# A change to a kernel

A Trainium2 kernel in raw Bass. Each change is traced through the code before it is run; then its result is given, and at the end why.

## The inputs

From the reference program:

~~~python
kernel_name = 'mk_sandwich_d1_jaxref_r4_70ec3f'
~~~

The reference program's inputs, by name, type and shape:

~~~text
L0_attn_x: float32 [4, 1024, 512]
L0_attn_qkv_w: float32 [16, 48]
L0_attn_conv_w0: float32 [8, 1, 3, 3]
L0_attn_conv_b0: float32 [8]
L0_attn_conv_w1: float32 [8, 1, 3, 3]
L0_attn_conv_b1: float32 [8]
L0_attn_proj_w: float32 [16, 16]
L0_attn_proj_b: float32 [16]
L0_attn_ln_w: float32 [16]
L0_attn_ln_b: float32 [16]
L0_ffn_w_gate: int8 [512, 2048]
L0_ffn_w_up: int8 [512, 2048]
L0_ffn_w_down: int8 [2048, 512]
L0_ffn_s_gate: float32 [2048]
L0_ffn_s_up: float32 [2048]
L0_ffn_s_down: float32 [512]
~~~

## The kernel

This version passes the check below. Parts that the changes do not touch are left out, as marked.

~~~python
from contextlib import ExitStack
import concourse.bass as bass
from concourse import mybir
P = 128
B, H, W = 4, 1024, 512
C = 16
HB = C // 2
WIN = 8
INTER = 2048
EPS = 1e-5
ROWS = 512
TILES = B * H // ROWS
NCH = ROWS // (4 * WIN)
EDGE = W // 2
SLICES = 2
NQ = ROWS // P
KB = W // P
MB = INTER // P
QKVL = 4 * P
XSCALE = 2.0 ** 10
SOFTMAX_SCALE = HB ** -0.5
F32 = mybir.dt.float32
F16 = mybir.dt.float16
I8 = mybir.dt.int8
I32 = mybir.dt.int32
ALU = mybir.AluOpType
ACT = mybir.ActivationFunctionType
AX = mybir.AxisListType
UNITS = 4
FIRST_CONSTS = 3
LATER = 9
CASTS = 3 * KB
SETUP_POOL = 4
LAG = 3
SPLITS = 4
ATT_LINKS = 20
def sandwich_kernel(nc, x, qkv_w, conv_w0, conv_b0, conv_w1, conv_b1, proj_w, proj_b, ln_w, ln_b,
                    w_gate, w_up, w_down, s_gate, s_up, s_down, scratch, out):
    with ExitStack() as ctx:
        def sb(name, shape, dt=F32):
            return ctx.enter_context(nc.sbuf_tensor(name, shape, dt))
        def pb(name, shape=(P, 512), dt=F32):
            return ctx.enter_context(nc.psum_tensor(name, list(shape), dt))
        def sem(name):
            return ctx.enter_context(nc.semaphore(name))
        wg = sb("wg", [P, KB, INTER], F16)
        wu = sb("wu", [P, KB, INTER], F16)
        wd = sb("wd", [P, MB, W], F16)
        wqkvl = sb("wqkvl", [P, 4, WIN, C])
        wprev = sb("wprev", [P, WIN, HB])
        wnext = sb("wnext", [P, WIN, HB])
        wproj = sb("wproj", [P, P])
        ident = sb("ident", [P, P])
        pair = sb("pair", [P, P])
        bproj = sb("bproj", [P, C])
        lnw = sb("lnw", [P, C])
        lnb = sb("lnb", [P, C])
        neghalf = sb("neghalf", [P, WIN])
        eps1 = sb("eps1", [P, WIN])
        epsx = sb("epsx", [P, NQ])
        epsc = sb("epsc", [P, 1])
        sgate = sb("sgate", [P, MB])
        sup = sb("sup", [P, MB])
        sdown = sb("sdown", [P, W])
        cbc = sb("cbc", [C, 1])
        pbias = sb("pbias", [P, C])
        msum = sb("msum", [P, 2])
        sprod = sb("sprod", [P, MB])
        top = sb("top", [P, 8])
        ones = sb("ones", [1, P])
        tokens = sb("tokens", [P, WIN + 2])
        xb = sb("xb", [P, WIN, EDGE])
        bst = sb("bst", [P, WIN, 6])
        mv = sb("mv", [P, WIN, 2])
        dmean = sb("dmean", [P, WIN])
        ln1 = sb("ln1", [P, 4, WIN])
        xt = sb("xt", [P, WIN, P])
        qkvl = sb("qkvl", [P, SLICES, WIN, QKVL])
        xl = sb("xl", [P, SLICES, WIN, P])
        prod = sb("prod", [P, 2, 4 * WIN * WIN * HB])
        sum4 = sb("sum4", [P, 2, 1024])
        probs = sb("probs", [P, 2, WIN, WIN, WIN])
        smax = sb("smax", [P, 2, WIN * WIN])
        ssum = sb("ssum", [P, 2 * WIN * WIN])
        attn = sb("attn", [P, 2, WIN, WIN, HB])
        catt = sb("catt", [P, 2, 4, P])
        cent = sb("cent", [P, WIN, WIN, C])
        csq = catt[:].rearrange("p u h (t c) -> p (u h) t c", c=C)
        cvar = sb("cvar", [P, WIN * WIN])
        crs = sb("crs", [P, WIN * WIN])
        ratt = sb("ratt", [P, WIN, C, C])
        early = ratt[:].rearrange("p h c t -> p (h c t)")
        wsm = early[0:C, 0:3 * C]
        wvt = early[0:C, 3 * C:6 * C].rearrange("p (f c) -> p f c", f=3)
        filt = early[0:C, P:P + 2 * HB * 9].rearrange("p (b n) -> p b n", b=2)
        pws = early[0:C, 3 * P:3 * P + C]
        cbr = early[0:C, 4 * P:5 * P]
        spread = early[0:C, 5 * P:6 * P]
        tapped = early[:, 6 * P:7 * P].rearrange("p (s t c) -> p s t c", s=2, t=WIN)
        o1 = sb("o1", [P, NQ, W])
        xr = sb("xr", [P, NQ, W])
        x1 = sb("x1", [P, NQ, W])
        fst = sb("fst", [P, NQ, 6])
        fmv = sb("fmv", [P, 3, NQ, 2])
        frs = sb("frs", [P, 3, 2, NQ])
        yst = sb("yst", [P, NQ, 6])
        xhi = sb("xhi", [P, KB, ROWS], F16)
        xlo = sb("xlo", [P, KB, ROWS], F16)
        gact = sb("gact", [P, 2, ROWS])
        fuse = sb("fuse", [P, 2, ROWS])
        fhi = sb("fhi", [P, SPLITS, ROWS], F16)
        flo = sb("flo", [P, SPLITS, ROWS], F16)
        y = o1
        ps_gate = pb("ps_gate")
        ps_up = pb("ps_up")
        ps_acc = [pb(f"ps_acc{q}") for q in range(NQ)]
        ps_t = pb("ps_t")
        ps_q = pb("ps_q")
        s_const = sem("s_const")
        s_const2 = sem("s_const2")
        s_wload = [sem("s_wload_g"), sem("s_wload_u"), sem("s_wload_d")]
        rows_spread = sem("rows_spread")
        tokens_done = sem("tokens_done")
        blocks_done = sem("blocks_done")
        wvt_done = sem("wvt_done")
        pws_done = sem("pws_done")
        cb_done = sem("cb_done")
        setup_dve = sem("setup_dve")
        bias_done = sem("bias_done")
        top_part = sem("top_part")
        top_row = sem("top_row")
        top_pow2 = sem("top_pow2")
        top_all = sem("top_all")
        scales_set = sem("scales_set")
        lnw_done = sem("lnw_done")
        pool_zero = sem("pool_zero")
        setup_pool = sem("setup_pool")
        w_cast = sem("w_cast")
        t_read = sem("t_read")
        q_read = sem("q_read")
        s_xb = sem("s_xb")
        ln1_chain = sem("ln1_chain")
        ln1_stats = sem("ln1_stats")
        ln1_pair = sem("ln1_pair")
        ln1_var = sem("ln1_var")
        ln1_pool = sem("ln1_pool")
        ln1_rs = sem("ln1_rs")
        xn_done = sem("xn_done")
        xt_tr = sem("xt_tr")
        qkv_done = sem("qkv_done")
        xl_done = sem("xl_done")
        att_chain = sem("att_chain")
        prod_done = sem("prod_done")
        half_done = sem("half_done")
        sub_done = sem("sub_done")
        exp_done = sem("exp_done")
        cat_done = sem("cat_done")
        cat_tr = sem("cat_tr")
        proj_done = sem("proj_done")
        sq_done = sem("sq_done")
        cvar_done = sem("cvar_done")
        crs_chain = sem("crs_chain")
        lnw_chain = sem("lnw_chain")
        crs_done = sem("crs_done")
        cn_done = sem("cn_done")
        ratt_done = sem("ratt_done")
        s_ratt = sem("s_ratt")
        s_o1 = sem("s_o1")
        s_xr = sem("s_xr")
        f_chain = sem("f_chain")
        f_stats = sem("f_stats")
        f_pool = sem("f_pool")
        f_rs = sem("f_rs")
        xr_sum = sem("xr_sum")
        fx_done = sem("fx_done")
        fx_tr = sem("fx_tr")
        xhi_done = sem("xhi_done")
        gate_done = sem("gate_done")
        up_done = sem("up_done")
        silu_done = sem("silu_done")
        fuse_done = sem("fuse_done")
        fhi_done = sem("fhi_done")
        flo_done = sem("flo_done")
        down_done = sem("down_done")
        y_chain = sem("y_chain")
        acc_read = sem("acc_read")
        y_stats = sem("y_stats")
        y_pool = sem("y_pool")
        y_rs = sem("y_rs")
        y_norm = sem("y_norm")
        y_sum = sem("y_sum")
        x1_done = sem("x1_done")
        s_out = sem("s_out")
        x_att = x.rearrange("b (s k h a) (e w) -> (b s) h k (a e) w", s=2, k=NCH, h=WIN, a=4, e=2)
        x_ffn = x.rearrange("b (hi lo s k g) n -> b s hi lo k (g n)", hi=2, lo=HB, s=2, g=2)
        out_ffn = out.rearrange("b (hi lo s k g) n -> b s hi lo k (g n)", hi=2, lo=HB, s=2, g=2)
        r_store = scratch.rearrange("t h (c k) (p w) -> t (k p) (h c) w", c=C, w=C)
        r_load = scratch.rearrange("t h (hi r) n -> t hi r h n", hi=2)
        def bank(i):
            return ps_q if i % 2 == 0 else ps_t
        def bank_read(i):
            return q_read if i % 2 == 0 else t_read
        def need(eng, s, value):
            if not (isinstance(value, int) and value <= 0):
                eng.wait_ge(s, value)
        def uses_of(step):
            if step[0] in ("xt_transpose", "cat_transpose"):
                return 1, 0
            if step[0] == "ln1_fin":
                return 0, 1
            if step[0] in ("qkv", "proj", "fx_transpose"):
                return (0, 1) if step[2] % 2 == 0 else (1, 0)
            return 0, 0
        def uses(steps):
            return [sum(uses_of(s)[i] for s in steps) for i in (0, 1)]
        def attention_steps(ahead):
            p, a, b, c = (1, 0), (1, 1), (2, 0), (2, 1)
            plan = [
                (1, ("qk", a, 0)), (3, ("cat_transpose", p, 0)), (4, ("cat_transpose", p, 1)), (5, ("ln1_stats", 2)),
                (6, ("proj", p, 0)), (6, ("proj", p, 1)), (7, ("qk", a, 1)), (8, ("ln1_fin", 2)),
                (9, ("square", p, 0)), (9, ("square", p, 1)), (10, ("qk", a, 2)), (10, ("ln1_apply", 2, 0)),
                (11, ("cent_var", p)), (11, ("ln1_apply", 2, 1)), (12, ("cent_std", p)), (12, ("qk", a, 3)),
                (13, ("softmax", a, 0)), (14, ("xt_transpose", b, 0)), (14, ("softmax", a, 1)), (14, ("exp", a, 0)),
                (15, ("xt_transpose", b, 1)), (15, ("cent_out", p)),
                (15, ("exp", a, 1)), (16, ("qkv", b, 0)), (16, ("pv", a, 0)), (17, ("qkv", b, 1)),
                (17, ("qkv", b, 2)), (18, ("pv", a, 1)), (18, ("qkv", b, 3)), (19, ("qkv", b, 4)), (20, ("pv", a, 2)),
                (20, ("qkv", b, 5)), (21, ("pv", a, 3)), (21, ("qkv", b, 6)), (22, ("qkv", b, 7)),
                (23, ("pv_sum", a, 2)), (23, ("pv_sum", a, 3)), (23, ("attn_out", a)), (24, ("load_xr", 1)),
                (25, ("qk", b, 0)), (26, ("cat_transpose", a, 0)), (26, ("cat_transpose", a, 1)), (26, ("qk", b, 1)),
                (27, ("qk", b, 2)), (28, ("proj", a, 0)), (27, ("token_bias", b)), (28, ("proj", a, 1)),
                (29, ("square", a, 0)), (29, ("square", a, 1)), (29, ("cent_var", a)), (29, ("xt_transpose", c, 0)),
                (30, ("cent_std", a)), (30, ("xt_transpose", c, 1)), (30, ("qk", b, 3)), (30, ("softmax", b, 0)),
                (31, ("cent_out", a)), (31, ("att_store", 1)), (32, ("qkv", c, 0)), (32, ("exp", b, 0)),
                (33, ("softmax", b, 1)), (33, ("qkv", c, 1)), (34, ("qkv", c, 2)), (35, ("exp", b, 1)),
                (35, ("pv", b, 0)), (35, ("qkv", c, 3)), (36, ("pv", b, 1)), (36, ("qkv", c, 4)),
                (37, ("qkv", c, 5)), (38, ("pv", b, 2)), (38, ("qkv", c, 6)), (39, ("qkv", c, 7)),
                (40, ("ffn_norm1", 1)), (41, ("norm1_add", 1)), (42, ("ffn_norm2", 1)), (42, ("token_bias", c)),
                (42, ("load_xb", 3)), (44, ("pv", b, 3)), (45, ("norm2_apply", 1))]
            if not ahead:
                plan = [(slot + 2 if slot >= 40 else slot, s) for slot, s in plan]
            return [(slot, s) for slot, s in plan if ahead or s[1] not in (2, 3, b, c)]
        def body_steps(first_half=True, ahead=True, before=True):
            plan = attention_steps(ahead) if first_half else []
            if not before:
                p = (1, 0)
                plan = [(0, ("pv", p, 2)), (1, ("pv", p, 3)), (2, ("pv_sum", p, 2)), (3, ("pv_sum", p, 3)),
                        (3, ("attn_out", p))] \
                    + [(max(slot, 5), step) for slot, step in plan]
            else:
                plan = [(0, ("attn_out", (1, 0)))] * first_half \
                    + [(2, ("finish", -1)), (8, ("finish_apply", -1)), (15, ("finish_add", -1, 0)),
                       (17, ("finish_add", -1, 1))] + plan
            plan.append((20, ("keep_x1", 0)))
            steps = []
            for m in range(MB):
                for i, part in enumerate(("gate", "up", "down")):
                    if part != "down":
                        steps.append((part, 0, m))
                    elif m >= LAG:
                        steps.append((part, 0, m - LAG))
                    if part == "down":
                        steps.append(("fuse", 0, m))
                    steps += [s for slot, s in plan if slot == 3 * m + i]
                    if m >= 1 and part != "down":
                        steps.append(("fuse_hi" if part == "gate" else "fuse_lo", 0, m - 1))
            fx = [("fx_transpose", 1, k) for k in range(KB)] if first_half else [None] * KB
            sums = [("pv_sum", (2, 0), u) for u in (2, 3)] if first_half and ahead else [None] * 2
            steps += [fx[0], ("down", 0, MB - 3), ("fuse_hi", 0, MB - 1), ("fuse_lo", 0, MB - 1), sums[0], fx[1],
                      ("down", 0, MB - 2), sums[1], fx[2], fx[3], ("down", 0, MB - 1)]
            return [s for s in steps if s]
        START = [("load_xb", 0), ("ln1_stats", 0), ("blocks", 0), ("ln1_fin", 0), ("scales", 0), ("ln1_apply", 0, 0), ("ln1_apply", 0, 1)] \
            + [("xt_transpose", (0, 0), u) for u in range(2)] \
            + [("qkv", (0, 0), h) for h in range(4)] + [("qk", (0, 0), 0)] \
            + [("qkv", (0, 0), h) for h in range(4, 8)] + [("token_bias", (0, 0))] \
            + [("qk", (0, 0), 1), ("qk", (0, 0), 2), ("qk", (0, 0), 3)] \
            + [("xt_transpose", (0, 1), u) for u in range(2)] + [("qkv", (0, 1), h) for h in range(2)] \
            + [("softmax", (0, 0), 0), ("exp", (0, 0), 0), ("softmax", (0, 0), 1), ("exp", (0, 0), 1)] + [("qkv", (0, 1), h) for h in range(2, 8)] \
            + [("token_bias", (0, 1)), ("load_xb", 1), ("pv", (0, 0), 0), ("cast", 0, 0), ("pv", (0, 0), 1), ("cast", 0, 1)] \
            + [("pv", (0, 0), 2), ("cast", 0, 2), ("pv", (0, 0), 3), ("pv_sum", (0, 0), 2), ("pv_sum", (0, 0), 3),
               ("attn_out", (0, 0)), ("cast", 0, 3)]
        p, a, b, c = (0, 0), (0, 1), (1, 0), (1, 1)
        BEFORE = [("qk", a, 0), ("cat_transpose", p, 0), ("cat_transpose", p, 1), ("ln1_stats", 1), ("proj", p, 0),
                  ("qk", a, 1), ("proj", p, 1), ("ln1_fin", 1), ("square", p, 0), ("square", p, 1), ("qk", a, 2),
                  ("cent_var", p), ("ln1_apply", 1, 0), ("cent_std", p), ("ln1_apply", 1, 1), ("xt_transpose", b, 0),
                  ("qk", a, 3), ("xt_transpose", b, 1), ("softmax", a, 0), ("exp", a, 0), ("cent_out", p), ("softmax", a, 1),
                  ("qkv", b, 0), ("exp", a, 1),
                  ("qkv", b, 1), ("pv", a, 0), ("qkv", b, 2), ("qkv", b, 3), ("cast", 0, 4), ("pv", a, 1),
                  ("qkv", b, 4), ("qkv", b, 5), ("cast", 0, 5), ("pv", a, 2), ("qkv", b, 6), ("qkv", b, 7),
                  ("cast", 0, 6), ("pv", a, 3), ("cast", 0, 7), ("pv_sum", a, 2), ("pv_sum", a, 3), ("attn_out", a), ("token_bias", b), ("load_xr", 0),
                  ("cast", 0, 8), ("qk", b, 0),
                  ("cat_transpose", a, 0), ("cat_transpose", a, 1), ("proj", a, 0), ("proj", a, 1), ("qk", b, 1),
                  ("square", a, 0), ("square", a, 1), ("cent_var", a), ("cent_std", a), ("qk", b, 2), ("cast", 0, 9),
                  ("cent_out", a), ("cast", 0, 10), ("cast", 0, 11), ("att_store", 0), ("xt_transpose", c, 0),
                  ("xt_transpose", c, 1), ("qk", b, 3), ("softmax", b, 0), ("exp", b, 0),
                  ("softmax", b, 1)] \
            + [("qkv", c, h) for h in range(2)] + [("exp", b, 1)] + [("qkv", c, h) for h in range(2, 8)] \
            + [("token_bias", c), ("load_xb", 2), ("pv", b, 0), ("ffn_norm1", 0), ("norm1_add", 0), ("ffn_norm2", 0),
               ("pv", b, 1), ("norm2_apply", 0)] + [("fx_transpose", 0, k) for k in range(KB)]
        FIRST = body_steps(before=False)
        MIDDLE = body_steps()
        LAST2 = body_steps(ahead=False)
        LAST1 = body_steps(first_half=False) + [("finish", 0), ("finish_apply", 0), ("finish_add", 0, 0), ("finish_add", 0, 1)]
        def walk(eng, todo):
            used = [0, 0]
            def run(steps, tile):
                for name, where, *rest in steps:
                    u = uses_of((name, where, *rest))
                    if name in todo:
                        at = tile + where if isinstance(where, int) else (tile + where[0], where[1])
                        skip = isinstance(tile, int) and name == "load_xb" and tile + where >= TILES
                        if not skip:
                            todo[name](at, *rest, used[0], used[1])
                    used[0] += u[0]
                    used[1] += u[1]
            run(START, 0)
            run(BEFORE, 0)
            run(FIRST, 0)
            n, before = uses(MIDDLE), list(used)
            with eng.Fori(1, TILES - 3) as t:
                used[:] = [before[i] + n[i] * (t - 1) for i in (0, 1)]
                run(MIDDLE, t)
            used[:] = [before[i] + n[i] * (TILES - 4) for i in (0, 1)]
            run(MIDDLE, TILES - 3)
            run(LAST2, TILES - 2)
            run(LAST1, TILES - 1)
        block = ctx.enter_context(nc.Block())
        @block.sync
        def _(sp):
            def load_xb(t, *_):
                need(sp, xt_tr, 4 * t)
                need(sp, xl_done, 4 * t)
                for h in range(WIN):
                    src = x_att[t, h] if isinstance(t, int) else x_att[bass.ds(t, 1), h].rearrange("o k p w -> (o k) p w")
                    sp.dma_start(xb[:, h, :], src).then_inc(s_xb, 16)
            def load_xr(t, *_):
                need(sp, x1_done, t)
                if isinstance(t, int) and t == 0:
                    sp.wait_ge(w_cast, 2 * KB)
                for hi in range(2):
                    if isinstance(t, int):
                        src = x_ffn[t // 2, t % 2, hi]
                    else:
                        src = x_ffn[bass.ds(t // 2, 1), bass.ds(t % 2, 1), hi].rearrange("b s lo k n -> (b s lo) k n")
                    dst = xr[:, 2 * hi:2 * hi + 2, :].rearrange("p q n -> p (q n)")
                    sp.dma_start(dst, src).then_inc(s_xr, 16)
            def att_store(t, *_):
                if isinstance(t, int) and t == 0:
                    sp.wait_ge(w_cast, CASTS)
                need(sp, s_out, 32 * (t - 1))
                need(sp, ratt_done, 2 * t + 2)
                dst = r_store[t] if isinstance(t, int) else r_store[bass.ds(t, 1)].rearrange("o p s w -> (o p) s w")
                sp.dma_start(dst, ratt[:].rearrange("p h c w -> p (h c) w")).then_inc(s_ratt, 16)
                for hi in range(2):
                    if hi == 0:
                        sp.wait_ge(s_ratt, 16 * t + 16)
                    elif isinstance(t, int) and t == 1:
                        sp.wait_ge(fx_tr, KB)
                    src = r_load[t, hi] if isinstance(t, int) else r_load[bass.ds(t, 1), hi].rearrange("o r h n -> (o r) h n")
                    dst = o1[:, 2 * hi:2 * hi + 2, :].rearrange("p g (h n) -> p (g h) n", n=P)
                    sp.dma_start(dst, src).then_inc(s_o1, 16)
            def finish_add(t, hi, *_):
                sp.wait_ge(y_sum, NQ * t + 2 * hi + 2)
                if isinstance(t, int):
                    dst = out_ffn[t // 2, t % 2, hi]
                else:
                    dst = out_ffn[bass.ds(t // 2, 1), bass.ds(t % 2, 1), hi].rearrange("b s lo k n -> (b s lo) k n")
                sp.dma_start(dst, y[:, 2 * hi:2 * hi + 2, :].rearrange("p q n -> p (q n)")).then_inc(s_out, 16)
            load_xb(0)
            sp.wait_ge(s_const2, 16 * LATER)
            for staged, w, loaded in zip((x1, xr, o1), (w_gate, w_up, w_down), s_wload):
                rows = w.shape[0] // P
                sp.dma_start(staged[:].rearrange("p q n -> p (q n)").bitcast(I32).rearrange("p (k n) -> p k n", k=rows),
                             w.rearrange("(k p) n -> p k n", p=P)).then_inc(loaded, 16)
            def load_later(t, *_):
                if not (isinstance(t, int) and t == 0):
                    load_xb(t)
            walk(sp, {"load_xb": load_later, "load_xr": load_xr, "att_store": att_store, "finish_add": finish_add})
            sp.wait_ge(s_out, 32 * TILES)
            sp.wait_ge(s_ratt, 16 * TILES)
        @block.tensor
        def _(pe):
            def ln1_fin(t, ut, uq):
                if isinstance(t, int) and t == 0:
                    pe.wait_ge(blocks_done, 1)
                pe.wait_ge(ln1_stats, t + 1)
                need(pe, q_read, uq)
                nc.tensor.matmul(ps_q[:, 0:2 * WIN], pair[:], mv[:].rearrange("p h s -> p (h s)"),
                                 start=True, stop=True).then_inc(ln1_pair, 1)
            def xt_transpose(at, u, ut, uq):
                t, g = at
                pe.wait_ge(xn_done, 2 * t + u + 1)
                need(pe, t_read, ut)
                for i in range(4):
                    mm = nc.tensor.transpose(ps_t[:, P * i:P * i + P], xb[:, 4 * u + i, P * g:P * g + P], ident[:])
                mm.then_inc(xt_tr, 1)
            def qkv(at, h, ut, uq):
                need(pe, bank_read(h), uq if h % 2 == 0 else ut)
                if h == 0:
                    pe.wait_ge(t_read, ut)
                mm = nc.tensor.matmul(bank(h)[:], xt[:, h, :], wqkvl[:].rearrange("p g t c -> p (g t c)"),
                                      start=True, stop=False, skip_group_check=True)
                down = bank(h)[:, 3 * P:4 * P].rearrange("p (t c) -> p t c", t=WIN)[:, :, HB:C]
                if h >= 1:
                    mm = nc.tensor.matmul(down, xt[:, h - 1, :], wprev[:], start=False, stop=(h == WIN - 1),
                                          skip_group_check=True)
                if h + 1 < WIN:
                    mm = nc.tensor.matmul(down, xt[:, h + 1, :], wnext[:], start=False, stop=True,
                                          skip_group_check=True)
                mm.then_inc(qkv_done, 1)
            def cat_transpose(at, u, ut, uq):
                t, g = at
                pe.wait_ge(cat_done, 2 * t + g + 1)
                need(pe, t_read, ut)
                for i in range(4):
                    mm = nc.tensor.transpose(ps_t[:, P * i:P * i + P], qkvl[:, g, 4 * u + i, 3 * P:4 * P], ident[:])
                mm.then_inc(cat_tr, 1)
            def proj(at, u, ut, uq):
                if isinstance(at[0], int) and at == (0, 0):
                    pe.wait_ge(scales_set, 1)
                pe.wait_ge(t_read, ut)
                if u == 0:
                    need(pe, q_read, uq)
                for i in range(4):
                    mm = nc.tensor.matmul(bank(u)[:, P * i:P * i + P], catt[:, u, i, :], wproj[:], start=True, stop=True)
                mm.then_inc(proj_done, 1)
            def fx_transpose(t, k, ut, uq):
                pe.wait_ge(fx_done, NQ * t + NQ)
                need(pe, bank_read(k), uq if k % 2 == 0 else ut)
                for q in range(NQ):
                    mm = nc.tensor.transpose(bank(k)[:, P * q:P * q + P], o1[:, q, P * k:P * k + P], ident[:])
                mm.then_inc(fx_tr, 1)
            def gate_or_up(ps, w, done):
                for k in range(KB):
                    for part, xs in enumerate((xhi, xlo)):
                        mm = nc.tensor.matmul(ps[:], w[:, k, :], xs[:, k, :], start=(k == 0 and part == 0),
                                              stop=(k == KB - 1 and part == 1))
                mm.then_inc(done, 1)
            def gate(t, m, ut, uq):
                if m == 0:
                    pe.wait_ge(t_read, ut)
                    pe.wait_ge(q_read, uq)
                need(pe, silu_done, MB * t + m)
                gate_or_up(ps_gate, wg[:, :, P * m:P * m + P], gate_done)
            def up(t, m, ut, uq):
                need(pe, fuse_done, MB * t + m)
                gate_or_up(ps_up, wu[:, :, P * m:P * m + P], up_done)
            def down(t, m, ut, uq):
                pe.wait_ge(flo_done, MB * t + m + 1)
                if m == 0:
                    need(pe, acc_read, NQ * t)
                for part, f in enumerate((fhi, flo)):
                    for q in range(NQ):
                        mm = nc.tensor.matmul(ps_acc[q][:], f[:, m % SPLITS, P * q:P * q + P], wd[:, m, :],
                                              start=(m == 0 and part == 0), stop=(m == MB - 1 and part == 1))
                mm.then_inc(down_done, 1)
            def blocks(t, ut, uq):
                pe.wait_ge(wvt_done, 3)
                nc.tensor.matmul(ps_acc[0][:, 0:3 * C], spread, wsm, start=True, stop=True)
                nc.tensor.matmul(ps_acc[0][:, 3 * C:6 * C], spread, wvt.rearrange("p f c -> p (f c)"),
                                 start=True, stop=True).then_inc(rows_spread, 1)
            def scales(t, ut, uq):
                pe.wait_ge(pws_done, 1)
                nc.tensor.matmul(ps_acc[1][:, 0:C], spread, pws, start=True, stop=True).then_inc(rows_spread, 1)
                pe.wait_ge(cb_done, 1)
                nc.tensor.matmul(ps_up[:, 0:C], cbr, pws, start=True, stop=True).then_inc(bias_done, 1)
                pe.wait_ge(top_part, 1)
                nc.tensor.transpose(ps_gate[0:1, 0:P], top[:, 0:1], ident[:]).then_inc(top_row, 1)
                pe.wait_ge(top_pow2, 1)
                nc.tensor.matmul(ps_acc[2][:, 0:1], ones[:], top[0:1, 2:3], start=True, stop=True).then_inc(top_all, 1)
            pe.wait_ge(setup_pool, SETUP_POOL)
            todo = {"ln1_fin": ln1_fin, "xt_transpose": xt_transpose, "qkv": qkv, "cat_transpose": cat_transpose,
                    "proj": proj, "fx_transpose": fx_transpose, "gate": gate, "up": up, "down": down,
                    "blocks": blocks, "scales": scales}
            def first_gate(t, m, ut, uq):
                if isinstance(t, int) and t == 0 and m == 0:
                    pe.wait_ge(w_cast, CASTS)
                    pe.wait_ge(scales_set, 1)
                gate(t, m, ut, uq)
# ... lines 479 to 481 left out
        def _(act):
            def ln1_apply(t, u, ut, uq):
                if u == 0:
                    act.wait_ge(ln1_rs, t + 1)
                for h in range(4 * u, 4 * u + 4):
                    a = nc.scalar.activation(xb[:, h, :], xb[:, h, :], ACT.Identity, bias=ln1[:, 3, h:h + 1],
                                             scale=ln1[:, 2, h:h + 1])
                a.then_inc(xn_done, 1)
            def xt_transpose(at, u, ut, uq):
                t, g = at
                act.wait_ge(xt_tr, 4 * t + 2 * g + u + 1)
                nc.scalar.activation(xt[:, 4 * u:4 * u + 4, :].rearrange("p h r -> p (h r)"), ps_t[:],
                                     ACT.Copy).then_inc(t_read, 1)
            def qkv(at, h, ut, uq):
                t, g = at
                act.wait_ge(qkv_done, WIN * (2 * t + g) + h + 1)
                if h == 0:
                    need(act, cat_tr, 2 * (2 * t + g) - 2)
                nc.scalar.activation(qkvl[:, g, h, :], bank(h)[:], ACT.Copy).then_inc(bank_read(h), 1)
            def exp(at, br, ut, uq):
                act.wait_ge(sub_done, 2 * (2 * at[0] + at[1]) + br + 1)
                pr = probs[:, br].rearrange("p w i j -> p (w i j)")
                nc.scalar.activation(pr, pr, ACT.Exp, scale=SOFTMAX_SCALE).then_inc(exp_done, 1)
            def cat_transpose(at, u, ut, uq):
                t, g = at
                act.wait_ge(cat_tr, 2 * (2 * t + g) + u + 1)
                need(act, cvar_done, 2 * t + g)
                nc.scalar.activation(catt[:, u].rearrange("p h r -> p (h r)"), ps_t[:], ACT.Copy).then_inc(t_read, 1)
            def square(at, u, ut, uq):
                act.wait_ge(bank_read(u), uq if u == 0 else ut)
                part = slice(4 * u, 4 * u + 4)
                nc.scalar.activation(csq[:, part].rearrange("p h t c -> p (h t c)"),
                                     cent[:, part].rearrange("p h t c -> p (h t c)"), ACT.Square).then_inc(sq_done, 1)
            def norm2_apply(t, ut, uq):
                act.wait_ge(f_rs, 2 * t + 2)
                for q in range(NQ):
                    nc.scalar.activation(o1[:, q, :], xr[:, q, :], ACT.Identity, bias=frs[:, 1, 1, q:q + 1],
                                         scale=frs[:, 1, 0, q:q + 1]).then_inc(fx_done, 1)
            def fx_transpose(t, k, ut, uq):
                act.wait_ge(fx_tr, KB * t + k + 1)
                nc.scalar.activation(xhi[:, k, :], bank(k)[:], ACT.Copy).then_inc(xhi_done, 1)
            def cent_std(at, ut, uq):
                n = 2 * at[0] + at[1]
                act.wait_ge(cvar_done, n + 1)
                need(act, cn_done, n)
                nc.scalar.activation(crs[:], cvar[:], ACT.Sqrt, bias=epsc[:]).then_inc(crs_done, 1)
            def cast(t, i, ut, uq):
                w, k = i // KB, i % KB
                if k == 0:
                    act.wait_ge(s_wload[w], 16)
                part = slice(k * INTER, k * INTER + INTER)
                staged = (x1, xr, o1)[w][:].rearrange("p q n -> p (q n)").bitcast(I8)
                dst = (wg[:].rearrange("p k n -> p (k n)"), wu[:].rearrange("p k n -> p (k n)"),
                       wd[:].rearrange("p m n -> p (m n)"))[w]
                nc.scalar.activation(dst[:, part], staged[:, part], ACT.Copy).then_inc(w_cast, 1)
            def gate(t, m, ut, uq):
                if isinstance(t, int) and t == 0 and m == 0:
                    act.wait_ge(scales_set, 1)
                act.wait_ge(gate_done, MB * t + m + 1)
                need(act, fuse_done, MB * t + m - 1)
                nc.scalar.activation(gact[:, m % 2, :], ps_gate[:], ACT.Silu,
                                     scale=sgate[:, m:m + 1]).then_inc(silu_done, 1)
            def fuse_hi(t, m, ut, uq):
                act.wait_ge(fuse_done, MB * t + m + 1)
                need(act, down_done, MB * t + m + 1 - SPLITS)
                nc.scalar.activation(fhi[:, m % SPLITS, :], fuse[:, m % 2, :], ACT.Copy).then_inc(fhi_done, 1)
            def finish_apply(t, ut, uq):
                act.wait_ge(y_rs, t + 1)
                for q in range(NQ):
                    nc.scalar.activation(y[:, q, :], y[:, q, :], ACT.Identity, bias=frs[:, 2, 1, q:q + 1],
                                         scale=frs[:, 2, 0, q:q + 1]).then_inc(y_norm, 1)
            def keep_x1(t, ut, uq):
                need(act, y_sum, NQ * t)
                if isinstance(t, int) and t == 0:
                    act.wait_ge(w_cast, CASTS)
                for q in range(NQ):
                    a = nc.scalar.activation(x1[:, q, :], xr[:, q, :], ACT.Identity, bias=frs[:, 0, 1, q:q + 1])
                a.then_inc(x1_done, 1)
# ... lines 560 to 571 left out
            for dst, src in ((sgate, s_gate), (sup, s_up)):
                act.dma_start(dst[:], src.rearrange("(m p) -> p m", p=P),
                              allow_slow_non_contiguous=True).then_inc(s_const2, 16)
            walk(act, {"ln1_apply": ln1_apply, "xt_transpose": xt_transpose, "qkv": qkv, "exp": exp,
                       "cat_transpose": cat_transpose, "square": square, "cent_std": cent_std,
                       "norm2_apply": norm2_apply, "fx_transpose": fx_transpose,
                       "gate": gate, "fuse_hi": fuse_hi, "finish_apply": finish_apply, "keep_x1": keep_x1,
                       "cast": cast})
        @block.gpsimd
        def _(pool):
            def inv_std(rs, nb, var, negmean, eps, chain, base, done, early=False):
                n = rs.shape[1]
                nc.gpsimd.tensor_tensor(rs, var, eps[:, 0:n], ALU.add).then_inc(chain, 1)
                pool.wait_ge(chain, base + 1)
                nc.gpsimd.tensor_tensor(rs, rs, neghalf[:, 0:n], ALU.pow).then_inc(chain, 1)
                pool.wait_ge(chain, base + 2)
                nc.gpsimd.tensor_tensor(nb, negmean, rs, ALU.mult).then_inc(done, 1)
            def ln1_fin(t, ut, uq):
                pool.wait_ge(ln1_var, t + 1)
                pool.wait_ge(q_read, uq + 1)
                inv_std(ln1[:, 2, :], ln1[:, 3, :], ln1[:, 0, :], ln1[:, 1, :], eps1, ln1_pool, 2 * t, ln1_rs)
            def token_bias(at, ut, uq):
                t, g = at
                pool.wait_ge(xn_done, 2 * t + 2)
                need(pool, ratt_done, 2 * t + g - 1)
                src = xb[:, :, P * g:P * g + P].rearrange("p h (t c) -> p h t c", c=C)
                dst = xl[:, g].rearrange("p h (t c) -> p (h t) c", c=C)
                nc.gpsimd.tensor_tensor(xl[:, g].rearrange("p h (t c) -> p h t c", c=C), src,
                                        lnb[:, None, None, :].broadcast_to([P, WIN, WIN, C]),
                                        ALU.add).then_inc(xl_done, 2)
            def halve(n, u, stage):
                pool.wait_ge(prod_done, 2 * UNITS * n + UNITS * stage + u + 1)
                return prod[:, u % 2, :], sum4[:, u % 2, :]
            def sum4_free(n, u, stage):
                links = [2, 4, 7, 9, 13, 15, 17, 19]
                i = UNITS * stage + u - 2
                need(pool, att_chain, ATT_LINKS * n + links[i] if i >= 0 else ATT_LINKS * (n - 1) + links[i])
            def qk(at, u, ut, uq):
                t, g = at
                n = 2 * t + g
                src, dst = halve(n, u, 0)
                sum4_free(n, u, 0)
                s = src.rearrange("p (s c) -> p s c", c=HB)
                nc.gpsimd.tensor_tensor(dst.rearrange("p (s c) -> p s c", c=4), s[:, :, 0:4], s[:, :, 4:8],
                                        ALU.add).then_inc(half_done, 1)
            def pv(at, u, ut, uq):
                t, g = at
                n = 2 * t + g
                src, dst = halve(n, u, 1)
                sum4_free(n, u, 1)
                s = src.rearrange("p (w jc) -> p w jc", jc=WIN * HB)
                nc.gpsimd.tensor_tensor(dst.rearrange("p (w jc) -> p w jc", jc=4 * HB), s[:, :, 0:4 * HB],
                                        s[:, :, 4 * HB:], ALU.add).then_inc(half_done, 1)
            def attn_add(at, ut, uq):
                t, g = at
                pool.wait_ge(att_chain, ATT_LINKS * (2 * t + g) + 20)
                cat = qkvl[:, g, :, 3 * P:4 * P].rearrange("p h (t c) -> p h t c", c=C)
                nc.gpsimd.tensor_tensor(cat[:, :, :, 0:HB], cat[:, :, :, 0:HB], attn[:, 0], ALU.add)
                cat1 = cat[:, :, :, HB:C].rearrange("p h t c -> p t h c")
                nc.gpsimd.tensor_tensor(cat1, cat1, attn[:, 1], ALU.add).then_inc(cat_done, 1)
            def cent_out(at, ut, uq):
                t, g = at
                n = 2 * t + g
# ... lines 635 to 645 left out
            def ffn_norm1(t, ut, uq):
                pool.wait_ge(f_stats, 2 * t + 1)
                need(pool, x1_done, t)
                inv_std(frs[:, 0, 0, :], frs[:, 0, 1, :], fmv[:, 0, :, 1], fmv[:, 0, :, 0], eps1, f_pool, 4 * t, f_rs)
            def ffn_norm2(t, ut, uq):
                pool.wait_ge(f_stats, 2 * t + 2)
                inv_std(frs[:, 1, 0, :], frs[:, 1, 1, :], fmv[:, 1, :, 1], fmv[:, 1, :, 0], epsx, f_pool, 4 * t + 2,
                        f_rs)
            def finish(t, ut, uq):
                pool.wait_ge(y_stats, t + 1)
                inv_std(frs[:, 2, 0, :], frs[:, 2, 1, :], fmv[:, 2, :, 1], fmv[:, 2, :, 0], eps1, y_pool, 2 * t, y_rs)
            def finish_add(t, u, ut, uq):
                pool.wait_ge(x1_done, t + 1)
                for q in range(2 * u, 2 * u + 2):
                    pool.wait_ge(y_norm, NQ * t + q + 1)
                    nc.gpsimd.tensor_tensor(y[:, q, :], y[:, q, :], x1[:, q, :], ALU.add).then_inc(y_sum, 1)
            def fuse_lo(t, m, ut, uq):
                pool.wait_ge(fhi_done, MB * t + m + 1)
                need(pool, down_done, MB * t + m + 1 - SPLITS)
                nc.gpsimd.tensor_tensor(flo[:, m % SPLITS, :], fuse[:, m % 2, :], fhi[:, m % SPLITS, :],
                                        ALU.subtract).then_inc(flo_done, 1)
# ... lines 667 to 686 left out
            def token_bias_first(at, ut, uq):
                if isinstance(at[0], int) and at == (0, 0):
                    pool.wait_ge(s_const2, 16 * LATER)
                token_bias(at, ut, uq)
            def cent_out_first(at, ut, uq):
                if isinstance(at[0], int) and at == (0, 0):
                    pool.wait_ge(lnw_done, 1)
                cent_out(at, ut, uq)
            walk(pool, {"ln1_fin": ln1_fin, "token_bias": token_bias_first, "qk": qk, "pv": pv, "attn_out": attn_add,
                        "cent_out": cent_out_first, "ffn_norm1": ffn_norm1,
                        "ffn_norm2": ffn_norm2, "finish": finish, "finish_add": finish_add, "fuse_lo": fuse_lo})
        @block.vector
        def _(dve):
            def mean_var(st, n, mean, var, chain, base, done, sign, scale=1.0):
                dve.wait_ge(chain, base + 1)
                nc.vector.tensor_tensor(mean, st[:, :, 1], st[:, :, 4], ALU.add)
                nc.vector.tensor_tensor(st[:, :, 0], st[:, :, 1], st[:, :, 4], ALU.subtract)
                nc.vector.tensor_tensor(st[:, :, 3], st[:, :, 2], st[:, :, 5], ALU.add).then_inc(chain, 1)
                dve.wait_ge(chain, base + 2)
                nc.vector.tensor_scalar(mean, mean, 0.5 * sign, None, ALU.mult)
                nc.vector.scalar_tensor_tensor(st[:, :, 0], st[:, :, 0], 0.25 * scale, st[:, :, 0], ALU.mult,
                                               ALU.mult).then_inc(chain, 1)
                dve.wait_ge(chain, base + 3)
                nc.vector.scalar_tensor_tensor(var, st[:, :, 3], scale / n, st[:, :, 0], ALU.mult,
                                               ALU.add).then_inc(done, 1)
            def ln1_stats_(t, ut, uq):
                dve.wait_ge(s_xb, 128 * t + 128)
                for h in range(WIN):
                    a = nc.vector.bn_stats(bst[:, h, :], xb[:, h, :])
                a.then_inc(ln1_chain, 1)
                mean_var(bst, EDGE, mv[:, :, 0], mv[:, :, 1], ln1_chain, 5 * t, ln1_stats, 1.0)
            def ln1_fin(t, ut, uq):
                dve.wait_ge(ln1_pair, t + 1)
                avg = ps_q[:, 0:2 * WIN].rearrange("p (h s) -> p h s", s=2)
                nc.vector.tensor_tensor(dmean[:], mv[:, :, 0], avg[:, :, 0], ALU.subtract).then_inc(ln1_chain, 1)
                dve.wait_ge(ln1_chain, 5 * t + 4)
                nc.vector.tensor_tensor(dmean[:], dmean[:], dmean[:], ALU.mult).then_inc(ln1_chain, 1)
                dve.wait_ge(ln1_chain, 5 * t + 5)
                nc.vector.tensor_tensor(ln1[:, 0, :], dmean[:], avg[:, :, 1], ALU.add).then_inc(ln1_var, 1)
                nc.vector.tensor_scalar(ln1[:, 1, :], avg[:, :, 0], -1.0, None, ALU.mult).then_inc(q_read, 1)
            def window(g, part, br, w):
                v = qkvl[:, g, :, P * part:P * part + P].rearrange("p h (t c) -> p h t c", c=C)
                return v[:, w, :, 0:HB] if br == 0 else v[:, :, w, HB:C]
            def products(at, u, stage, left, right):
                t, g = at
                n = 2 * t + g
                need(dve, half_done, 2 * UNITS * n + UNITS * stage + u - 1)
                for i in range(4):
                    br, w = u // 2, 4 * (u % 2) + i
                    dst = prod[:, u % 2, 512 * i:512 * i + 512].rearrange("p (i j c) -> p i j c", i=WIN, j=WIN)
                    a = nc.vector.tensor_tensor(dst, left(g, br, w), right(g, br, w), ALU.mult)
                a.then_inc(prod_done, 1)
            def reduce_unit(at, u, stage, dst):
                t, g = at
                n = 2 * t + g
                dve.wait_ge(half_done, 2 * UNITS * n + UNITS * stage + u + 1)
                link = ATT_LINKS * n + ([1, 3, 6, 8][u] if stage == 0 else 12 + 2 * u)
                if stage == 0:
                    a = sum4[:, u % 2, :].rearrange("p (s c) -> p s c", c=4)
                    lo, hi, one, two = a[:, :, 0:2], a[:, :, 2:4], a[:, :, 0], a[:, :, 1]
                else:
                    a = sum4[:, u % 2, :].rearrange("p (w jc) -> p w jc", jc=4 * HB)
                    lo, hi, one, two = a[:, :, 0:2 * HB], a[:, :, 2 * HB:], a[:, :, 0:HB], a[:, :, HB:2 * HB]
# ... lines 750 to 752 left out
            def scores_at(u):
                return probs[:, u // 2, 4 * (u % 2):4 * (u % 2) + 4].rearrange("p w i j -> p (w i j)")
            def attn_at(u):
                return attn[:, u // 2, 4 * (u % 2):4 * (u % 2) + 4].rearrange("p w i c -> p (w i) c")
            def qk(at, u, ut, uq):
                t, g = at
                if u == 0 or u == 1 and isinstance(t, int) and at == (0, 0):
                    dve.wait_ge(q_read, uq)
                    dve.wait_ge(t_read, ut)
                if u >= 2:
                    reduce_unit(at, u - 2, 0, scores_at(u - 2))
                products(at, u, 0,
                         lambda g, br, w: window(g, 0, br, w)[:, :, None, :].broadcast_to([P, WIN, WIN, HB]),
                         lambda g, br, w: window(g, 1, br, w)[:, None, :, :].broadcast_to([P, WIN, WIN, HB]))
            def softmax(at, br, ut, uq):
                t, g = at
                n = 2 * t + g
# ... lines 770 to 776 left out
                nc.vector.tensor_tensor(pr, pr, smax[:, br, :, None].broadcast_to([P, WIN * WIN, WIN]),
                                        ALU.subtract).then_inc(sub_done, 1)
            def pv(at, u, ut, uq):
                t, g = at
                n = 2 * t + g
# ... lines 782 to 794 left out
            def pv_sum(at, u, ut, uq):
                reduce_unit(at, u, 1, attn_at(u))
            def attn_out(at, ut, uq):
                t, g = at
                n = 2 * t + g
                dve.wait_ge(att_chain, ATT_LINKS * n + 19)
                o = attn[:].rearrange("p b w i c -> p (b w i) c")
                nc.vector.tensor_tensor(o, o, ssum[:, :, None].broadcast_to([P, 2 * WIN * WIN, HB]),
                                        ALU.mult).then_inc(att_chain, 1)
            def proj(at, u, ut, uq):
                t, g = at
                dve.wait_ge(proj_done, 2 * (2 * t + g) + u + 1)
                need(dve, ratt_done, 2 * t + g)
                nc.vector.tensor_tensor(cent[:, 4 * u:4 * u + 4].rearrange("p h t c -> p (h t) c"),
                                        bank(u)[:].rearrange("p (s c) -> p s c", c=C),
                                        bproj[:, None, :].broadcast_to([P, 4 * WIN, C]), ALU.add).then_inc(bank_read(u), 1)
            def cent_var(at, ut, uq):
                t, g = at
                dve.wait_ge(sq_done, 2 * (2 * t + g) + 2)
                nc.vector.tensor_reduce(cvar[:], csq.rearrange("p h t c -> p (h t) c"), AX.X,
                                        ALU.add).then_inc(cvar_done, 1)
            def cent_out(at, ut, uq):
                t, g = at
                dve.wait_ge(crs_done, 2 * t + g + 1)
                nc.vector.reciprocal(crs[:], crs[:]).then_inc(crs_chain, 1)
                dve.wait_ge(crs_chain, 2 * t + g + 1)
                c = cent[:].rearrange("p h t c -> p (h t) c")
                nc.vector.tensor_tensor(c, c, crs[:, :, None].broadcast_to([P, WIN * WIN, C]),
                                        ALU.mult).then_inc(cn_done, 1)
            def row_stats(src, i, st, chain, base, done, scale=1.0):
                for q in range(NQ):
                    a = nc.vector.bn_stats(st[:, q, :], src[:, q, :])
                a.then_inc(chain, 1)
                mean_var(st, W, fmv[:, i, :, 0], fmv[:, i, :, 1], chain, base, done, -1.0, scale)
            def ffn_norm1(t, ut, uq):
                dve.wait_ge(s_o1, 32 * (t + 1))
                row_stats(o1, 0, fst, f_chain, 6 * t, f_stats)
            def norm1_add(t, ut, uq):
                dve.wait_ge(f_rs, 2 * t + 1)
                dve.wait_ge(s_xr, 32 * t + 32)
                for q in range(NQ):
                    nc.vector.scalar_tensor_tensor(xr[:, q, :], o1[:, q, :], frs[:, 0, 0, q:q + 1], xr[:, q, :],
                                                   ALU.mult, ALU.add).then_inc(xr_sum, 1)
            def ffn_norm2(t, ut, uq):
                dve.wait_ge(xr_sum, NQ * t + NQ)
                row_stats(xr, 1, fst, f_chain, 6 * t + 3, f_stats, XSCALE ** -2)
            def fx_transpose(t, k, ut, uq):
                dve.wait_ge(xhi_done, KB * t + k + 1)
                nc.vector.tensor_tensor(xlo[:, k, :], bank(k)[:], xhi[:, k, :],
                                        ALU.subtract).then_inc(bank_read(k), 1)
            def fuse_step(t, m, ut, uq):
                dve.wait_ge(up_done, MB * t + m + 1)
                dve.wait_ge(silu_done, MB * t + m + 1)
                need(dve, flo_done, MB * t + m - 1)
                nc.vector.scalar_tensor_tensor(fuse[:, m % 2, :], ps_up[:], sup[:, m:m + 1], gact[:, m % 2, :],
                                               ALU.mult, ALU.mult).then_inc(fuse_done, 1)
            def finish(t, ut, uq):
                dve.wait_ge(down_done, MB * t + MB)
                if not (isinstance(t, int) and t == TILES - 1):
                    dve.wait_ge(fx_tr, KB * (t + 2))
                else:
                    dve.wait_ge(s_out, 32 * t)
                for q in range(NQ):
                    nc.vector.tensor_tensor(y[:, q, :], ps_acc[q][:], sdown[:], ALU.mult).then_inc(acc_read, 1)
                dve.wait_ge(acc_read, NQ * t + NQ)
                row_stats(y, 2, yst, y_chain, 3 * t, y_stats)
            nc.vector.memset(ones[:], 1.0).then_inc(wvt_done, 1)
            steps = [0]
            def link(ins):
                steps[0] += 1
                ins.then_inc(setup_dve, 1)
                dve.wait_ge(setup_dve, steps[0])
            dve.wait_ge(s_const, 16 * FIRST_CONSTS)
            for br in range(2):
                f = filt[:, br, :].rearrange("p (c f) -> p f c", f=9)
                part = slice(HB * br, HB * br + HB)
                nc.vector.tensor_tensor(wvt[:, :, part],
                                        wsm[:, None, 2 * C + HB * br:2 * C + HB * br + HB].broadcast_to([C, 3, HB]),
                                        f[:, 3:6, :] if br == 0 else f[:, 1:8:3, :], ALU.mult).then_inc(wvt_done, 1)
            def blocks(t, ut, uq):
                dve.wait_ge(rows_spread, 1)
                dve.wait_ge(tokens_done, 1)
                rows = ps_acc[0][:, 0:6 * C].rearrange("p (f c) -> p f c", c=C)
                def marked(dst, f, chans, s):
                    n = chans.stop - chans.start
                    return nc.vector.tensor_tensor(dst, rows[:, f, None, chans].broadcast_to([P, WIN, n]),
                                                   tokens[:, s:s + WIN, None].broadcast_to([P, WIN, n]), ALU.mult)
# ... lines 882 to 891 left out
            def scales(t, ut, uq):
                dve.wait_ge(s_const2, 16 * LATER)
                for mat, mean, done in ((pws, msum[0:C, 0:1], pws_done), (pbias[:], msum[:, 1:2], setup_dve)):
                    link(nc.vector.tensor_reduce(mean, mat, AX.X, ALU.add))
                    link(nc.vector.tensor_scalar(mean, mean, 1.0 / C, None, ALU.mult))
                    if mat is pws:
                        nc.vector.tensor_scalar(mat, mat, mean, None, ALU.subtract).then_inc(done, 1)
                    else:
                        link(nc.vector.tensor_scalar(mat, mat, mean, None, ALU.subtract))
                nc.vector.tensor_copy(cbr, cbc[:].broadcast_to([C, P])).then_inc(cb_done, 1)
# ... lines 902 to 922 left out
                dve.wait_ge(scales_set, 1)
            walk(dve, {"ln1_stats": ln1_stats_, "ln1_fin": ln1_fin, "qk": qk, "softmax": softmax, "pv": pv,
                       "attn_out": attn_out, "proj": proj, "cent_var": cent_var, "cent_out": cent_out,
                       "ffn_norm1": ffn_norm1, "norm1_add": norm1_add, "ffn_norm2": ffn_norm2,
                       "fx_transpose": fx_transpose, "fuse": fuse_step, "pv_sum": pv_sum,
                       "finish": finish, "blocks": blocks, "scales": scales})
_INS = ["L0_attn_x", "L0_attn_qkv_w", "L0_attn_conv_w0", "L0_attn_conv_b0", "L0_attn_conv_w1", "L0_attn_conv_b1",
        "L0_attn_proj_w", "L0_attn_proj_b", "L0_attn_ln_w", "L0_attn_ln_b", "L0_ffn_w_gate", "L0_ffn_w_up",
        "L0_ffn_w_down", "L0_ffn_s_gate", "L0_ffn_s_up", "L0_ffn_s_down"]
def kernel(**inputs):
# ... lines 933 to 938 left out
    for name in _INS:
# ... lines 940 to 943 left out
        args.append(nc.dram_tensor(f"in_{name}", a.shape, _mybir.dt.from_np(a.dtype), kind="ExternalInput").ap())
    scratch = nc.dram_tensor("attn_rows", (TILES, WIN, C * NCH, P), F32, kind="Internal").ap()
    out = nc.dram_tensor("out_x", (B, H, W), F32, kind="ExternalOutput").ap()
# ... lines 947 to 950 left out
~~~

## The check

Each version is built for the chip and then run in the instruction-level simulator with its race detector on. The run must end, and the outputs must be finite and agree with the reference within bounds. A version can fail by a data race, a semaphore race, a deadlock, NaN or inf, wrong values, a read of memory that it has not written, or a refusal by the build. The simulator fills memory that was never written with NaN and refuses most reads of bytes that still belong to an earlier tile. The race detector takes semaphore waits and drains, with what follows from them, as order. Queue order serves between TensorE's matmuls and transposes, except in the row-tile case below; on another engine it does not order a compute instruction's write after an earlier compute instruction's read, whatever the distance. It also counts as data races, when nothing orders them, two engines on one PSUM bank and 32-partition quadrant, reads included; two matmuls from different row tiles of one tiling mode into one bank and quadrant; and two Pool instructions in which different Q7 cores both read or both write the same 16 partitions, the cores being counted from each operand's start partition. A wait on an engine's compute instruction covers its earlier compute instructions. Most reads of SBUF or PSUM bytes last written under another tensor's name are refused, padding included.

## Change 1, to the kernel above

~~~diff
--- before.py
+++ after.py
@@ -216,28 +216,27 @@
         def attention_steps(ahead):
             p, a, b, c = (1, 0), (1, 1), (2, 0), (2, 1)
             plan = [
-                (1, ("qk", a, 0)), (3, ("cat_transpose", p, 0)), (4, ("cat_transpose", p, 1)), (5, ("ln1_stats", 2)),
-                (6, ("proj", p, 0)), (6, ("proj", p, 1)), (7, ("qk", a, 1)), (8, ("ln1_fin", 2)),
+                (1, ("qk", a, 0)), (3, ("cat_transpose", p, 0)), (4, ("cat_transpose", p, 1)), (6, ("proj", p, 0)),
+                (6, ("proj", p, 1)), (6, ("ln1_stats", 2)), (7, ("qk", a, 1)), (9, ("ln1_fin", 2)),
                 (9, ("square", p, 0)), (9, ("square", p, 1)), (10, ("qk", a, 2)), (10, ("ln1_apply", 2, 0)),
                 (11, ("cent_var", p)), (11, ("ln1_apply", 2, 1)), (12, ("cent_std", p)), (12, ("qk", a, 3)),
-                (13, ("softmax", a, 0)), (14, ("xt_transpose", b, 0)), (14, ("softmax", a, 1)), (14, ("exp", a, 0)),
-                (15, ("xt_transpose", b, 1)), (15, ("cent_out", p)),
-                (15, ("exp", a, 1)), (16, ("qkv", b, 0)), (16, ("pv", a, 0)), (17, ("qkv", b, 1)),
+                (13, ("softmax", a, 0)), (14, ("xt_transpose", b, 0)), (14, ("softmax", a, 1)), (15, ("xt_transpose", b, 1)),
+                (15, ("cent_out", p)), (15, ("exp", a, 0)), (15, ("exp", a, 1)), (16, ("qkv", b, 0)), (16, ("pv", a, 0)), (17, ("qkv", b, 1)),
                 (17, ("qkv", b, 2)), (18, ("pv", a, 1)), (18, ("qkv", b, 3)), (19, ("qkv", b, 4)), (20, ("pv", a, 2)),
                 (20, ("qkv", b, 5)), (21, ("pv", a, 3)), (21, ("qkv", b, 6)), (22, ("qkv", b, 7)),
                 (23, ("pv_sum", a, 2)), (23, ("pv_sum", a, 3)), (23, ("attn_out", a)), (24, ("load_xr", 1)),
-                (25, ("qk", b, 0)), (26, ("cat_transpose", a, 0)), (26, ("cat_transpose", a, 1)), (26, ("qk", b, 1)),
-                (27, ("qk", b, 2)), (28, ("proj", a, 0)), (27, ("token_bias", b)), (28, ("proj", a, 1)),
+                (25, ("qk", b, 0)), (26, ("cat_transpose", a, 0)), (26, ("qk", b, 1)),
+                (27, ("cat_transpose", a, 1)), (27, ("qk", b, 2)), (28, ("proj", a, 0)), (27, ("token_bias", b)), (28, ("proj", a, 1)),
                 (29, ("square", a, 0)), (29, ("square", a, 1)), (29, ("cent_var", a)), (29, ("xt_transpose", c, 0)),
                 (30, ("cent_std", a)), (30, ("xt_transpose", c, 1)), (30, ("qk", b, 3)), (30, ("softmax", b, 0)),
-                (31, ("cent_out", a)), (31, ("att_store", 1)), (32, ("qkv", c, 0)), (32, ("exp", b, 0)),
-                (33, ("softmax", b, 1)), (33, ("qkv", c, 1)), (34, ("qkv", c, 2)), (35, ("exp", b, 1)),
+                (31, ("cent_out", a)), (31, ("att_store", 1)), (32, ("qkv", c, 0)),
+                (33, ("softmax", b, 1)), (33, ("qkv", c, 1)), (34, ("qkv", c, 2)), (34, ("exp", b, 0)), (35, ("exp", b, 1)),
                 (35, ("pv", b, 0)), (35, ("qkv", c, 3)), (36, ("pv", b, 1)), (36, ("qkv", c, 4)),
                 (37, ("qkv", c, 5)), (38, ("pv", b, 2)), (38, ("qkv", c, 6)), (39, ("qkv", c, 7)),
                 (40, ("ffn_norm1", 1)), (41, ("norm1_add", 1)), (42, ("ffn_norm2", 1)), (42, ("token_bias", c)),
-                (42, ("load_xb", 3)), (44, ("pv", b, 3)), (45, ("norm2_apply", 1))]
+                (42, ("load_xb", 3)), (44, ("pv", b, 3)), (46, ("norm2_apply", 1))]
             if not ahead:
-                plan = [(slot + 2 if slot >= 40 else slot, s) for slot, s in plan]
+                plan = [(min(slot + 2, 47) if slot >= 40 else slot, s) for slot, s in plan]
             return [(slot, s) for slot, s in plan if ahead or s[1] not in (2, 3, b, c)]
         def body_steps(first_half=True, ahead=True, before=True):
             plan = attention_steps(ahead) if first_half else []
~~~

### Trace

Step 1. The diff only reorders entries of `plan` in `attention_steps`; no engine function changes.
- `ln1_stats` (tile +2) goes from slot 5 to slot 6, after both `proj` p. It touches xb, bst, mv, ln1_chain, ln1_stats.
- `ln1_fin` goes from slot 8 to slot 9, ahead of the squares. It touches ps_q, q_read, ln1_pair, ln1_var, ln1_rs.
- `exp a 0` goes from slot 14 to slot 15, after `xt_transpose b 1` and `cent_out p`. It touches probs[:,0], sub_done, exp_done.
- `cat_transpose a 1` goes from slot 26 to slot 27, after `qk b 1` and before `qk b 2`. It touches ps_t, catt, cat_tr, t_read.
- `exp b 0` goes from slot 32 to slot 34, after `softmax b 1` and `qkv c 1`, `c 2`.
- `norm2_apply` goes from slot 45 to slot 46; for `ahead=False` the shift becomes `min(slot + 2, 47)`. It touches xr, o1, frs, fx_done.

Step 2. Is any step lost or doubled? `body_steps` takes `slot == 3 * m + i`, so slots 0 to 47 exist. With ahead, 46 is emitted. Without ahead, 46+2=48 would vanish, but the `min` gives 47, which is where the old 45+2 stood. The others at 40, 41, 42 become 42, 43, 44. The pv b 3 entry is filtered out. Each entry of the old plan appears exactly once in the new one. In FIRST, `max(slot, 5)` puts qk a 0 and both p cat_transposes at 5, with proj at 6 and ln1_stats after them. Nothing vanishes.

Step 3. Do the counters `ut`, `uq` shift for anyone? Uses of ps_t or ps_q come from transposes, ln1_fin, qkv, proj and fx_transpose. Old order around the first hunk: cat p0 (t), cat p1 (t), proj 0 (q), proj 1 (t), ln1_fin (q). New order: the same. The moved cat a 1 is still the next t use after cat a 0, because `qk b 1` uses nothing; proj a 0 at 28 still follows. Among the steps that use neither bank, the readers of the counts in these bodies are `qk` at u==0 (slots 1, 25), square (9, 29), and gate at m==0; the steps that use a bank read them too, in an unchanged order. ln1_fin stands before the squares in the slot-9 list, so square 0 still waits for a `q_read` count that includes ln1_fin. No number changes, and `n = uses(MIDDLE)` is unaffected.

Step 4. Does DVE hang with ln1_stats behind proj? DVE slot 6 waits for `proj_done`. PE slot 6 runs gate 2 (silu_done of m=1), then proj, waiting on t_read from the ACT cat copies at slots 3 and 4. ACT cat p waits for cat_tr, hence `cat_done` from Pool's attn_out at slot 0, or slot 3 in FIRST. None of this needs ln1_stats. DVE then runs stats, needing s_xb, which SP issued at slot 42 of the tile before. PE slot 7 `up 2` needs fuse 1, from slot 5. DVE slot 8 fuse 2 needs up 2 and silu 2, neither behind ln1_fin. PE slot 9 runs gate 3 and then ln1_fin, with ln1_stats already posted. No cycle.

Step 5. Does ln1_fin at 9 starve ACT? At slot 9 ACT runs gate 3, which needs `fuse_done` for fuse 0 and 1, and then the squares. Square 0 waits on q_read including ln1_fin. DVE supplies it after `ln1_pair`, and PE after gate 3. PE gate 3 needs silu 2, given by ACT at slot 6. Pool at slot 9 waits for ln1_var and q_read uq+1, both from DVE's ln1_fin. ACT ln1_apply at 10 then gets ln1_rs. Everything flows forward, so this is free of deadlock.

Step 6. Are the write-after-read guards still in place for the moved statistics? bst and mv are rewritten by `nc.vector.bn_stats` and mean_var. The last readers were the previous mean_var, whose `ln1_stats` increment PE waits for before `ln1_pair`, and ln1_fin's dmean, covered by `dve.wait_ge(ln1_chain, 5 * t + 4)`. PE's read of mv is covered by the ln1_pair wait. ln1[:,2:4] is rewritten by Pool after ln1_var. That chain runs back through s_xb to SP's `need(sp, xt_tr, 4 * t)`, hence to the last tile's xn_done. cent, written by DVE proj, is held by `need(dve, ratt_done, 2 * t + g)`, which does not depend on ln1_stats. These hold on every trip from T=1 to TILES-3.

Step 7. Does ps_q suffer a bank conflict? PE ln1_fin waits `need(pe, q_read, uq)`, so proj 0 has been drained by DVE. The next ps_q writer is qkv b 0 at slot 16, waiting on q_read after `ln1[:, 1, :]` is computed. One bank, one engine at a time, as the Trainium skill's PSUM page demands.

Step 8. exp a 0 on ACT now follows gate 5 and xt_transpose b 1. Could softmax or pv on DVE wait for it in a ring? Parts of softmax and pv are left out. Even if DVE stopped at softmax a 1 for exp_done, ACT's path needs only: gate 5 (PE gate 5 after silu 4, and fuse 0 to 3), and PE xt b 1 after t_read from ACT's xt b 0. DVE fuse 4 precedes softmax a 1. So ACT reaches exp without anything later on DVE. The order exp 0, exp 1 stays, so exp_done keeps its meaning. pv a 0 remains at 16.

Step 9. exp b 0 at 34: ACT passes gate 11, qkv c 1, fuse_hi 10, then qkv c 2. fuse_hi 10 needs fuse 10, which DVE runs at 32, before softmax b 1 at 33, and down 6, done at m=9. The qkv copies need PE and the bank counters only; qkv c 0 wants cat_tr of both a halves, from slots 26 and 27. softmax b 1 works by its index on probs[:,1], while exp b 0 touches probs[:,0] after its own `sub_done`. pv b 0 is still at 35. Closed on the printed lines.

Step 10. cat_transpose a 1: PE waits `need(pe, t_read, ut)`, so ACT has copied cat a 0 out of ps_t. ACT waits cvar_done 2t+g, so csq (the same bytes as catt) has been reduced for p. proj a 0 at 28 waits t_read for both copies. ACT gate 9 now sits between the two copies and needs PE gate 9, ahead of PE cat a 1, itself needing silu 8. No loop arises. After cat a 1, qkvl slice 1 is next overwritten by qkv c, at 32 and later.

Step 11. norm2_apply at 46: ACT waits f_rs from Pool slot 42. PE fx_transpose, after slot 47, waits `fx_done, NQ * t + NQ`; up 15 and down 12 do not. ACT fuse_hi 14 now runs earlier, which frees Pool and PE. It reads xr before keep_x1 in the next tile, whose x1_done gates load_xr. o1 is next written by finish, behind `fx_tr, KB * (t + 2)`. All guards sit after the new place.

Step 12. Weighing: no count, buffer or wait changes, and every moved step still precedes its consumers. The riskiest new placement is exp b 0 after softmax b 1, since softmax and pv are partly unseen; ACT's forward progress closes the deadlock side, and sub_done with the index br closes the data side. The forecast is that the version passes.

Verdict before the run: it passes the check (chance of passing: 94 in 100).

### Result

The version passed the check.

## Why change 1 passed

A near version deadlocked:

~~~text
DeadlockException: Deadlock detected!
simulate(): machine quiescent with 10 timeline(s) still parked — deadlock:
  The program has branches, so an instruction said to be still to come may never run.
  Core 0: PE is stuck at I-2910 (EventSemaphore, just before kernel.py:429): fx_done (Sem158) is 28 and must be >= 32. Everything found on this core that adds to it has run; ACT I-4321 (Activation, kernel.py:517) is the last in program order.
[cut]
~~~

From that version to this one:

~~~diff
--- before.py
+++ after.py
@@ -218,8 +218,8 @@
             plan = [
                 (1, ("qk", a, 0)), (3, ("cat_transpose", p, 0)), (4, ("cat_transpose", p, 1)), (6, ("proj", p, 0)),
-                (6, ("proj", p, 1)), (6, ("ln1_stats", 2)), (7, ("qk", a, 1)), (8, ("ln1_fin", 2)),
+                (6, ("proj", p, 1)), (6, ("ln1_stats", 2)), (7, ("qk", a, 1)), (9, ("ln1_fin", 2)),
                 (9, ("square", p, 0)), (9, ("square", p, 1)), (10, ("qk", a, 2)), (10, ("ln1_apply", 2, 0)),
                 (11, ("cent_var", p)), (11, ("ln1_apply", 2, 1)), (12, ("cent_std", p)), (12, ("qk", a, 3)),
-                (13, ("softmax", a, 0)), (13, ("xt_transpose", b, 0)), (14, ("softmax", a, 1)), (14, ("xt_transpose", b, 1)),
+                (13, ("softmax", a, 0)), (14, ("xt_transpose", b, 0)), (14, ("softmax", a, 1)), (15, ("xt_transpose", b, 1)),
                 (15, ("cent_out", p)), (15, ("exp", a, 0)), (15, ("exp", a, 1)), (16, ("qkv", b, 0)), (16, ("pv", a, 0)), (17, ("qkv", b, 1)),
                 (17, ("qkv", b, 2)), (18, ("pv", a, 1)), (18, ("qkv", b, 3)), (19, ("qkv", b, 4)), (20, ("pv", a, 2)),
@@ -237,5 +237,5 @@
                 (42, ("load_xb", 3)), (44, ("pv", b, 3)), (46, ("norm2_apply", 1))]
             if not ahead:
-                plan = [(slot + 2 if slot >= 40 else slot, s) for slot, s in plan]
+                plan = [(min(slot + 2, 47) if slot >= 40 else slot, s) for slot, s in plan]
             return [(slot, s) for slot, s in plan if ahead or s[1] not in (2, 3, b, c)]
         def body_steps(first_half=True, ahead=True, before=True):
~~~

The place most open to breaking is the `norm2_apply` move from slot 45 to 46. `body_steps` emits a step only where `slot == 3 * m + i`; with `MB` at 16 that means slots 0 to 47, and a later slot is dropped silently. LAST2 uses `ahead=False`, which adds 2 to slots of 40 and up, so 46 would become 48. `min(slot + 2, 47)` keeps it at 47, where the old 45 + 2 landed and still ahead of the `fx_transpose` steps appended after the loop. This rule comes from the code.

The near version has 46 with the bare `slot + 2`. `TILES` is 8, so LAST2 runs with tile 6 and its `norm2_apply` concerns tile 7. Tiles 0 to 6 give 7 × 4 = 28 increments of `fx_done`, while PE's `pe.wait_ge(fx_done, NQ * t + NQ)` asks for 32 at t = 7. The message says exactly that: 28, must be >= 32, and everything found that adds to it has run. The kernel before the change used the bare shift safely because its largest slot was 45.

For the other moves, `ut` and `uq` keep their values, because the order of bank uses does not change, and each moved step still precedes its consumers.

On a chip. No chip run of this version is shown, and a pass in the simulator leaves that open.

The trace in hindsight. The forecast was right. Step 2 decided it: without the `min`, "46+2=48 would vanish", and 47 is the last slot; the near version's message confirms that arithmetic. Recounted: 45 + 2 = 47, the shifted 42, 43 and 44, `fuse_done` of 4 for gate 5, `down_done` of 7 for `fuse_hi` 10, and the unchanged order of bank uses around both hunks. Steps 8 and 9 rested partly on left-out lines of `softmax` and `pv`, as the trace said of them; the pass settles those doubts for the simulator.

To carry over. When a plan step is moved to a later slot, compute its slot in every variant that shifts the plan and compare it with the last slot the loop emits, since an equality match drops a later one silently. Then look for the wait that counts the dropped step's increments.
